# A change to a kernel

A Trainium2 kernel in raw Bass. Each change is traced through the code before it is run; then its result is given, and at the end why.

## The inputs

From the reference program:

~~~python
kernel_name = 'mk_gnn_resnorm_d1_gnn_r8_9e3543'
~~~

The reference program's inputs, by name, type and shape:

~~~text
x: float32 [384, 1024]
src: int32 [6144]
dst: int32 [6144]
edge_type_5: int32 [6144]
L0_gnn_edge_type_weights: float32 [4]
L0_gnn_wq: float32 [1024, 1024]
L0_gnn_bq: float32 [1024]
L0_gnn_wk: float32 [1024, 1024]
L0_gnn_bk: float32 [1024]
L0_gnn_wv: float32 [1024, 1024]
L0_gnn_bv: float32 [1024]
L0_gnn_wiq: float32 [1024, 1024]
L0_gnn_biq: float32 [1024]
L0_gnn_wik: float32 [1024, 1024]
L0_gnn_bik: float32 [1024]
L0_gnn_wiv: float32 [1024, 1024]
L0_gnn_biv: float32 [1024]
L0_gnn_wo: float32 [1024, 1024]
L0_gnn_bo: float32 [1024]
~~~

## The kernel

This version passes the check below. Parts that the changes do not touch are left out, as marked.

~~~python
from contextlib import ExitStack
import concourse.bass as bass
import numpy as np
from concourse import mybir
F32 = mybir.dt.float32
F32R = mybir.dt.float32r
BF16 = mybir.dt.bfloat16
FP16 = mybir.dt.float16
I32 = mybir.dt.int32
ACT = mybir.ActivationFunctionType
ALU = mybir.AluOpType
AX_X = mybir.AxisListType.X
ds = bass.ds
P = 128
N = 384
NT = N // P
F = 1024
KT = F // P
HEADS = 16
D = F // HEADS
PAIRS = HEADS // 2
HALF = 512
ETYPES = 4
LN_EPS = 1e-5
E = 6144
CHUNKS = E // P
GC = 8
GROUPS = CHUNKS // GC
GE = GC * P
PACK = 8
DH = N // PACK
RING = 4
L1_TILES = 3 * KT
IV_TILE = L1_TILES
PAIR_TILE = IV_TILE + KT
WO_TILE = PAIR_TILE + 2 * PAIRS
TILES = WO_TILE + KT
LAST_TILES = TILES - RING
SCORE_PLACES = (1, 3, 4)
LEAD = 2
POOL_COLS = 896
FIRST_COLS = 448
WARM_UP = 22
HALVES = (slice(0, HALF), slice(HALF, F))
V2_PIECES = [[(2 * n + h, HALVES[h]) for h in range(2)] for n in range(NT)]
OUT_PIECES = [[(6, HALVES[0]), (7, HALVES[1])], [(0, HALVES[0]), (1, HALVES[1])],
              [(3, HALVES[0]), (4, slice(HALF, F - HALF // 2)), (2, slice(F - HALF // 2, F))]]
NEG = -3.0e38
SCALE = 1.0 / 8.0
BITS = slice(0, DH)
CODES = slice(DH, 2 * DH)
def gnn_layer(nc, x_t, x_rows, weights, bias_cols, bias_rows, edge_weights, edge_cols, edge_rows,
              key_rows, src_rows, out):
    with ExitStack() as ctx:
        def sb(name, shape, dt):
            return ctx.enter_context(nc.sbuf_tensor(name, shape, dt))
        def sem(name):
            return ctx.enter_context(nc.semaphore(name))
# ... lines 59 to 81 left out
        def w_part(t, s, cols):
            if isinstance(t, int) and t >= LAST_TILES:
                place = slice((t - LAST_TILES) * F + cols.start, (t - LAST_TILES) * F + cols.stop)
                return h_hi_flat[:, place], h_lo_flat[:, place]
            return w_hi[:, s, cols], w_lo[:, s, cols]
        def x_raw(s):
            return v2_flat[:, 2 * N * s:2 * N * (s + 1)].rearrange("p (k n) -> p k n", k=2)
        v2_16 = v2_flat.bitcast(BF16)
        node_hot = v2_16[:, 0:NT * GE].rearrange("p (t e) -> p t e", t=NT)
        edge_hot = v2_16[:, NT * GE:2 * NT * GE].rearrange("p (c s) -> p c s", c=GC)
        keyb = probs[:, :, :].rearrange("p a b -> p (a b)")[:, 0:2 * GE].rearrange("p (s e) -> p s e", s=2)
        res_flat = res[:, :, :].rearrange("p a b -> p (a b)")
        srcb = res_flat[:, 0:GE].bitcast(FP16).rearrange("p (s e) -> p s e", s=2)
        later = res_flat[:, GE:GE + GE // 2].bitcast(BF16)
        sel, picked = (res_flat[:, GE + GE // 2 + i * N:GE + GE // 2 + (i + 1) * N].rearrange("p (c d) -> p c d", c=GC)
                       for i in range(2))
# ... lines 98 to 102 left out
        dhi, dlo3, bit, one_i, code_i, packed_i = (
            sb(n, [P, CHUNKS], I32) for n in ("dhi", "dlo3", "bit", "one_i", "code_i", "packed_i"))
        dlo = sb("dlo", [P, CHUNKS], I32)
        four = sb("four", [P, CHUNKS], F32)
        bitf, codef = sb("bitf", [P, CHUNKS], F32), sb("codef", [P, CHUNKS], F32)
# ... lines 108 to 111 left out
        node_f = sb("node_f", [P, NT], F32)
        mov = sb("mov", [P, GC, 2 * DH], BF16)
        table = sb("table", [P, NT, 2 * DH], F32)
        table_bits = sb("table_bits", [P, NT, DH], BF16)
        n_later = sb("n_later", [P, GC], F32)
        occ_i, hit = sb("occ_i", [P, GC], I32), sb("hit", [P, GC], I32)
        lose, win_bit, win_code = (sb(n, [P, GC], F32) for n in ("lose", "win_bit", "win_code"))
# ... lines 119 to 126 left out
        bank = [ctx.enter_context(nc.psum_tensor(f"bank{i}", [P, HALF], F32)) for i in range(8)]
# ... lines 128 to 130 left out
        gather_ps = bank[5][:, 0:GC * DH].rearrange("p (c d) -> p c d", c=GC)
        scatter_ps, last_scatter_ps = (b[:, 0:NT * 2 * DH].rearrange("p (t d) -> p t d", t=NT)
                                       for b in (bank[4], acc[1]))
        def v_pair(a):
            return v2[:, :, ds(a * P, P)].rearrange("p n (h d) -> p n h d", h=2)
        def v_split(vp, par):
            return vp[:, par, :, :].rearrange("p n (z d) -> p n z d", z=3)[:, :, 0:3:2, :]
# ... lines 138 to 145 left out
        x_hi_done, x_lo_done = sem("x_hi_done"), sem("x_lo_done")
# ... lines 147 to 153 left out
        at_ready, a_ready, mov_ready, table_ready = (
            sem(n) for n in ("at_ready", "a_ready", "mov_ready", "table_ready"))
        gathered, scattered = sem("gathered"), sem("scattered")
# ... lines 157 to 170 left out
        dve_step = sem("dve_step")
# ... lines 172 to 175 left out
        def _(sp):
            def first_tile(s):
                sp.dma_start(w_raw[:, s, :], weights[s, :, :]).then_inc(raw_loaded[s], 16)
            def load_tile(t, s):
                sp.wait_ge(w_hi_done, t - RING + 1)
                sp.wait_ge(w_lo_dve, t - RING + 1)
                sp.wait_ge(w_lo_pool, t - RING + 1)
                sp.dma_start(w_raw[:, s, :], weights[ds(t, 1), :, :].rearrange("a p n -> (a p) n"))\
                  .then_inc(raw_loaded[s], 16)
            def load_rows(g, slot):
                sp.dma_start(keyb[:, slot, :], key_rows[ds(g, 1), :].to_broadcast([P, GE]))\
                  .then_inc(rows_loaded, 16)
                sp.dma_start(srcb[:, slot, :], src_rows[ds(g, 1), :].to_broadcast([P, GE]))\
                  .then_inc(rows_loaded, 16)
# ... lines 190 to 203 left out
            with sp.Fori(1, GROUPS) as g:
                sp.wait_ge(rows_loaded, 32 * g)
                sp.wait_ge(mov_ready, g)
                load_rows(g, ds(g % 2, 1))
                for s in range(RING):
                    load_tile(4 * g + s, s)
            with sp.Fori(GROUPS, TILES // RING) as g:
                for s in range(RING):
                    load_tile(4 * g + s, s)
# ... lines 213 to 217 left out
            sp.wait_ge(stored, 16 * 2 * NT)
        @block.gpsimd
        def _(pool):
            nc.gpsimd.iota(iota_i[:, :], pattern=[[1, N]], base=0, channel_multiplier=0).then_inc(consts, 1)
            nc.gpsimd.iota(node_i[:, :], pattern=[[P, NT]], base=0, channel_multiplier=1).then_inc(consts, 1)
            nc.gpsimd.memset(later[:, :], 1.0).then_inc(pool_step, 1)
            nc.gpsimd.memset(ident[:, :], 0.0).then_inc(pool_step, 1)
            pool.wait_ge(pool_step, 2)
            nc.gpsimd.affine_select(out=later[:, :], in_=later[:, :], compare_op=ALU.is_gt, fill=0.0, base=0,
                                    pattern=[[1, GE]], channel_multiplier=-1).then_inc(consts, 1)
            nc.gpsimd.affine_select(out=ident[:, :], in_=ident[:, :], compare_op=ALU.not_equal, fill=1.0, base=0,
                                    pattern=[[1, P]], channel_multiplier=-1).then_inc(consts, 1)
            for t in range(LEAD):
                pool.wait_ge(w_hi_done, t + 1)
                nc.gpsimd.tensor_tensor(w_lo[:, t, 0:FIRST_COLS], w_raw[:, t, 0:FIRST_COLS],
                                        w_hi[:, t, 0:FIRST_COLS].bitcast(F32), ALU.subtract).then_inc(w_lo_pool, 1)
            pool.wait_ge(x_lo_done, 4)
            nc.gpsimd.memset(edge_hot, 0.0).then_inc(a_ready, 1)
            def low_part(t, s):
                pool.wait_ge(w_hi_done, t + 1)
                hi, lo = w_part(t, s, slice(0, POOL_COLS))
                nc.gpsimd.tensor_tensor(lo, w_raw[:, s, 0:POOL_COLS], hi.bitcast(F32), ALU.subtract)\
                    .then_inc(w_lo_pool, 1)
            def v_low(a, par):
                pool.wait_ge(vp_hi_done, a + 1)
                for n in range(NT):
                    ins = nc.gpsimd.tensor_tensor(v_split(vp_lo, par)[:, n, :, :], v_pair(a)[:, n, :, :],
                                                  v_split(vp_hi, par)[:, n, :, :].bitcast(F32), ALU.subtract)
                ins.then_inc(vp_lo_done, 1)
            with pool.Fori(0, (PAIR_TILE - IV_TILE + L1_TILES) // RING) as g:
                for s in range(RING):
                    low_part(RING * g + (s + LEAD), (s + LEAD) % RING)
            def step(j, par):
                t = PAIR_TILE + 2 * j
                s0 = (2 * par + LEAD) % RING
                if not (isinstance(j, int) and j == 0):
                    v_low(j - 1, 1 - par)
                low_part(t + LEAD, s0)
                low_part(t + LEAD + 1, s0 + 1)
            step(0, 0)
            step(1, 1)
            pool.wait_ge(res_loaded, 16)
            pool.wait_ge(bo_loaded, 16)
            for n in range(NT):
                nc.gpsimd.tensor_tensor(res[:, n, :], res[:, n, :], row[:, :], ALU.add).then_inc(res_ready, 1)
            with pool.Fori(1, PAIRS // 2) as jj:
                step(2 * jj, 0)
                step(2 * jj + 1, 1)
# ... lines 266 to 269 left out
        def _(act):
            act.dma_start(er[:, :, :], edge_rows).then_inc(edges_loaded, 16)
            act.dma_start(ec[:, :, :], edge_cols).then_inc(edges_loaded, 16)
            act.wait_ge(consts_dve, 1)
            nc.scalar.activation(std[:, 0:1], ident4[:, 0:1], ACT.Copy)
            def high_part(t, s, raws):
                act.wait_ge(raw_loaded[s], 16 * raws)
                nc.scalar.activation(w_part(t, s, slice(0, F))[0], w_raw[:, s, :], ACT.Copy).then_inc(w_hi_done, 1)
            def split(t, s, raws):
                act.wait_ge(tile_done, t - RING + 1)
                high_part(t, s, raws)
            high_part(0, 0, 1)
            for s in range(4):
                act.wait_ge(x_loaded[s], 16)
                nc.scalar.activation(x_hi[:, 2 * s:2 * s + 2, :], x_raw(s), ACT.Copy).then_inc(x_hi_done, 1)
            high_part(1, 1, 1)
            act.wait_ge(small_loaded, 32)
            act.wait_ge(consts_dve, 2)
            with act.Fori(0, L1_TILES // RING) as g:
                for s in range(RING):
                    t = RING * g + s
                    high_part(t + LEAD, (s + LEAD) % RING, g + 1 + (s + LEAD) // RING)
                    act.wait_ge(tile_done, t + 1)
                    nc.scalar.activation(h_hi[:, ds(t, 1), :].rearrange("p a n -> p (a n)"), acc[s % 2][:, 0:N],
                                         ACT.Identity, bias=bcol[:, ds(t, 1)]).then_inc(acc_hi, 1)
                    if s == 1:
                        act.wait_ge(scattered, g + 1)
                    if s in (1, 2):
                        for c in range(GC // 2 * (s - 1), GC // 2 * s):
                            ins = nc.scalar.activation(edge_hot[:, c, :], iota_h[:, :], ACT.Square,
                                                       bias=src_neg[:, ds(GC * g + c, 1)])
                        ins.then_inc(act_step, 1)
                    if s == 3:
                        for c in range(2):
                            act.wait_ge(act_step, 2 * g + 2)
                            part = edge_hot[:, GC // 2 * c:GC // 2 * (c + 1), :]
                            ins = nc.scalar.activation(part, part, ACT.Relu, bias=1.0, scale=-1.0)
                        ins.then_inc(a_ready, 1)
            nc.scalar.activation(ew_abs[:, :], ew[:, :], ACT.Abs).then_inc(act_step, 1)
            act.wait_ge(act_step, 2 * GROUPS + 1)
            nc.scalar.activation(ew_exp[:, :], ew_abs[:, :], ACT.Exp, scale=-1.0).then_inc(act_step, 1)
            act.wait_ge(act_step, 2 * GROUPS + 2)
            nc.scalar.activation(ew_ln[:, :], ew_exp[:, :], ACT.Ln, bias=1.0).then_inc(soft_a, 1)
            for t in range(IV_TILE, PAIR_TILE):
                split(t + LEAD, (t + LEAD) % RING, (t + LEAD) // RING + 1)
            def evacuate(t, u, slot, which):
                act.wait_ge(tile_done, t + 1)
                nc.scalar.activation(qk_hi[:, 2 * slot + which, :], acc[which][:, 0:N], ACT.Identity,
                                     bias=bcol[:, ds(u, 1)]).then_inc(acc_hi, 1)
            def att_high(a):
                act.wait_ge(pv_done, 2 * NT * (a + 1))
                nc.scalar.activation(att_hi[:, ds(a, 1), :].rearrange("p a n -> p (a n)"), bank[5][:, 0:N],
                                     ACT.Copy).then_inc(att_hi_done, 1)
            def v_high(a, par):
                nc.scalar.activation(v_split(vp_hi, par), v_pair(a), ACT.Copy).then_inc(vp_hi_done, 1)
            def exps(a, tiles=range(2 * NT)):
                for i in tiles:
                    act.wait_ge(masked, 2 * NT * a + (i + 1))
                    nc.scalar.activation(probs[:, i, :], probs[:, i, :], ACT.Exp, bias=neg_max[:, i:i + 1],
                                         scale=-1.0, accum_out=row_sum[:, i:i + 1]).then_inc(exp_done, 1)
            def pt_high(a, groups):
                for g in groups:
                    act.wait_ge(pt_ready, 2 * NT * a + (g + 1))
                    if g >= NT:
                        act.wait_ge(pv_done, 2 * NT * a + (g - NT + 1))
                    nc.scalar.activation(pt_hi[:, g % 3, :], pt_bank[g % 3][:, 0:N], ACT.Copy)\
                        .then_inc(pt_hi_done, 1)
            def step(j, par, first=0):
                t = PAIR_TILE + 2 * j
                a = j - 1
# ... lines 340 to 343 left out
                if attend:
                    if isinstance(j, int) and a == 0:
                        act.wait_ge(v2_ready, 2 * NT)
                        act.dma_start(res[:, :, :], x_rows).then_inc(res_loaded, 16)
                        act.dma_start(row[:, :], bias_rows[1:2, :].to_broadcast([P, F])).then_inc(bo_loaded, 16)
                    v_high(a, 1 - par)
                    if not (isinstance(j, int) and j < 2):
# ... lines 351 to 371 left out
            pt_high(a, (0, 1))
            act.wait_ge(tile_done, WO_TILE)
            for i in range(RING):
                if i == 2:
# ... lines 376 to 381 left out
            for n in range(NT):
                act.wait_ge(var_ready, n + 1)
                nc.scalar.activation(std[:, n:n + 1], mean_var[:, n, 1:2], ACT.Sqrt, bias=LN_EPS)\
                    .then_inc(std_ready, 1)
                act.wait_ge(rstd_ready, n + 1)
                right = res[:, n, HALF:F]
                nc.scalar.activation(right, right, ACT.Identity, bias=shift[:, n:n + 1], scale=rstd[:, n:n + 1])\
                    .then_inc(right_ready, 1)
        @block.vector
        def _(dve):
            steps = [0, 0]
            def then_settle(ins):
                steps[1] += 1
                ins.then_inc(dve_step, 1)
                dve.wait_ge(dve_step, steps[0] + steps[1])
            def new_part(before):
                steps[0], steps[1] = before, 0
            nc.vector.memset(ident4[:, :], 0.0).then_inc(consts_dve, 1)
            nc.vector.memset(vp_hi[:, :, :, D:2 * D].bitcast(F32), 0.0)
            nc.vector.memset(vp_lo[:, :, :, D:2 * D].bitcast(F32), 0.0).then_inc(acc_free, 2)
            nc.vector.memset(table[:, :, :], 0.0).then_inc(gathered, 1)
            nc.vector.memset(one_i[:, :], 1)
            nc.vector.memset(mov[:, :, :], 0.0).then_inc(mov_ready, 1)
            dve.wait_ge(edges_loaded, 32)
            then_settle(nc.vector.tensor_copy(er_src[:, :], er[:, 0, :]))
            nc.vector.scalar_tensor_tensor(out=er_key[:, :], in0=er[:, 0, :], scalar=float(N), in1=er[:, 1, :],
                                           op0=ALU.mult, op1=ALU.add).then_inc(edge_prep, 1)
            def low_part(t, s, cols=POOL_COLS):
                dve.wait_ge(w_hi_done, t + 1)
                hi, lo = w_part(t, s, slice(cols, F))
                nc.vector.tensor_tensor(lo, w_raw[:, s, cols:F], hi.bitcast(F32), ALU.subtract)\
                    .then_inc(w_lo_dve, 1)
            low_part(0, 0, FIRST_COLS)
            for s in range(4):
                dve.wait_ge(x_hi_done, s + 1)
                nc.vector.tensor_tensor(x_lo[:, 2 * s:2 * s + 2, :], x_raw(s),
                                        x_hi[:, 2 * s:2 * s + 2, :].bitcast(F32), ALU.subtract)\
                    .then_inc(x_lo_done, 1)
            low_part(1, 1, FIRST_COLS)
            src_i, dst_i, typ_i = ec[:, 0, :], ec[:, 1, :], ec[:, 2, :]
            nc.vector.tensor_scalar(src_neg[:, :], src_i, -1.0, None, ALU.mult)
            nc.vector.scalar_tensor_tensor(out=key[:, :], in0=src_i, scalar=float(N), in1=dst_i,
                                           op0=ALU.mult, op1=ALU.add)
            nc.vector.tensor_scalar(dhi[:, :], dst_i, 3, None, ALU.logical_shift_right)
            nc.vector.tensor_scalar(four[:, :], typ_i, 0.0, float(ETYPES), ALU.is_equal, ALU.mult)
            then_settle(nc.vector.tensor_scalar(dlo[:, :], dst_i, PACK - 1, None, ALU.bitwise_and))
            nc.vector.tensor_tensor(bit[:, :], one_i[:, :], dlo[:, :], ALU.logical_shift_left)
            nc.vector.tensor_tensor(code_i[:, :], four[:, :], typ_i, ALU.add)
            then_settle(nc.vector.tensor_scalar(dlo3[:, :], dlo[:, :], 3.0, None, ALU.mult))
            then_settle(nc.vector.tensor_tensor(packed_i[:, :], code_i[:, :], dlo3[:, :], ALU.logical_shift_left))
            nc.vector.tensor_copy(bitf[:, :], bit[:, :])
            nc.vector.tensor_copy(codef[:, :], packed_i[:, :])
            dve.wait_ge(consts, 4)
            nc.vector.tensor_copy(iota_h[:, :], iota_i[:, :]).then_inc(consts_dve, 1)
            then_settle(nc.vector.tensor_copy(node_f[:, :], node_i[:, :]))
            def one_hots_by_node(g, slot):
                dve.wait_ge(rows_loaded, 32 * g + 32)
                dve.wait_ge(gathered, g + 1)
                for t in range(NT):
                    ins = nc.vector.tensor_scalar(node_hot[:, t, :], srcb[:, slot, :].rearrange("p a e -> p (a e)"),
                                                  node_f[:, t:t + 1], None, ALU.is_equal)
                ins.then_inc(at_ready, 1)
                dve.wait_ge(mov_ready, g + 1)
                nc.vector.tensor_tensor(sel[:, :, :], iota_i[:, None, 0:DH].to_broadcast([P, GC, DH]),
                                        dhi[:, ds(GC * g, GC)].unsqueeze(2).to_broadcast([P, GC, DH]),
                                        ALU.is_equal)
            def count_later(g, slot, chunks):
                for c in chunks:
                    n = GE - P * c
                    dve.wait_ge(dve_step, steps[0] + steps[1] - 2)
                    steps[1] += 1
                    nc.vector.scalar_tensor_tensor(
                        out=unread[:, c % 3, 0:n], in0=keyb[:, slot, P * c:GE].rearrange("p a e -> p (a e)"),
                        scalar=key[:, ds(GC * g + c, 1)], in1=later[:, 0:n],
                        op0=ALU.is_equal, op1=ALU.mult, accum_out=n_later[:, c:c + 1]).then_inc(dve_step, 1)
            def choose(g):
                mine = ds(GC * g, GC)
                dve.wait_ge(gathered, g + 2)
                then_settle(nc.vector.tensor_tensor(picked[:, :, :], gather_ps, sel[:, :, :], ALU.mult))
                with nc.allow_low_precision(reason="one term of each sum is not 0, and it is an integer below 256"):
                    then_settle(nc.vector.reduce_sum(occ_i[:, :], picked[:, :, :], axis=AX_X))
                then_settle(nc.vector.tensor_tensor(hit[:, :], occ_i[:, :], bit[:, mine], ALU.bitwise_and))
                then_settle(nc.vector.tensor_tensor(lose[:, :], hit[:, :], n_later[:, :], ALU.add))
                nc.vector.scalar_tensor_tensor(out=win_bit[:, :], in0=lose[:, :], scalar=0.0, in1=bitf[:, mine],
                                               op0=ALU.is_equal, op1=ALU.mult)
                then_settle(nc.vector.scalar_tensor_tensor(out=win_code[:, :], in0=lose[:, :], scalar=0.0,
                                                           in1=codef[:, mine], op0=ALU.is_equal, op1=ALU.mult))
                nc.vector.tensor_tensor(mov[:, :, BITS], sel[:, :, :],
                                        win_bit[:, :].unsqueeze(2).to_broadcast([P, GC, DH]), ALU.mult)
                nc.vector.tensor_tensor(mov[:, :, CODES], sel[:, :, :],
                                        win_code[:, :].unsqueeze(2).to_broadcast([P, GC, DH]), ALU.mult)\
                    .then_inc(mov_ready, 1)
            def add_to_table(g, sums):
                dve.wait_ge(scattered, g + 1)
                then_settle(nc.vector.tensor_tensor(table[:, :, :], sums, table[:, :, :], ALU.add))
                nc.vector.tensor_copy(table_bits[:, :, :], table[:, :, BITS]).then_inc(table_ready, 1)
            def evacuate(t, s):
                dve.wait_ge(acc_hi, t + 1)
                nc.vector.scalar_tensor_tensor(
                    out=h_lo[:, ds(t, 1), :].rearrange("p a n -> p (a n)"), in0=acc[s % 2][:, 0:N],
                    scalar=bcol[:, ds(t, 1)],
                    in1=h_hi[:, ds(t, 1), :].rearrange("p a n -> p (a n)").bitcast(F32),
                    op0=ALU.add, op1=ALU.subtract).then_inc(acc_free, 1)
            dve.wait_ge(small_loaded, 32)
            before = steps[1]
            STEPS_PER_GROUP = 6 + GC
            with dve.Fori(0, GROUPS) as g:
                new_part(STEPS_PER_GROUP * g + before)
                t = RING * g
                slot = ds(g % 2, 1)
                low_part(t + LEAD, 2)
                one_hots_by_node(g, slot)
                count_later(g, slot, range(0, 1))
                evacuate(t, 0)
                add_to_table(g, scatter_ps)
                low_part(t + LEAD + 1, 3)
                count_later(g, slot, range(1, 3))
                evacuate(t + 1, 1)
                low_part(t + LEAD + 2, 0)
                count_later(g, slot, range(3, GC))
                evacuate(t + 2, 2)
                choose(g)
                low_part(t + LEAD + 3, 1)
                evacuate(t + 3, 3)
                assert steps[1] == STEPS_PER_GROUP
            new_part(STEPS_PER_GROUP * GROUPS + before)
            def lows(t):
                low_part(t + LEAD, (t + LEAD) % RING)
            lows(IV_TILE)
            lows(IV_TILE + 1)
            add_to_table(GROUPS, last_scatter_ps)
            then_settle(nc.vector.tensor_copy(tab_i[:, :, :], table[:, :, CODES]))
            for r in range(PACK):
                ins = nc.vector.tensor_scalar(field[:, :, :, r], tab_i[:, :, :], 3 * r, PACK - 1,
                                              ALU.logical_shift_right, ALU.bitwise_and)
            then_settle(ins)
            then_settle(nc.vector.tensor_copy(codes, field[:, :, :, :].rearrange("p t d r -> p t (d r)")))
            then_settle(nc.vector.tensor_scalar(ident4[:, :], ident[:, :], float(ETYPES), None, ALU.mult))
            for t in range(NT):
                ins = nc.vector.scalar_tensor_tensor(out=diag[:, t, :], in0=codes[:, t, t * P:(t + 1) * P],
                                                     scalar=0.0, in1=ident4[:, :], op0=ALU.is_equal,
                                                     op1=ALU.mult)
            then_settle(ins)
            for t in range(NT):
                block_t = codes[:, t, t * P:(t + 1) * P]
                ins = nc.vector.tensor_tensor(block_t, block_t, diag[:, t, :], ALU.add)
            then_settle(ins)
            lows(IV_TILE + 2)
            then_settle(nc.vector.tensor_scalar(ew_pos[:, :], ew[:, :], 0.0, None, ALU.max))
            dve.wait_ge(soft_a, 1)
            then_settle(nc.vector.tensor_tensor(soft[:, :], ew_ln[:, :], ew_pos[:, :], ALU.add))
            then_settle(nc.vector.tensor_scalar(soft[:, :], soft[:, :], 1.0 / SCALE, None, ALU.mult))
            then_settle(nc.vector.tensor_scalar(mask[:, :, :], codes, 0.0, NEG, ALU.is_equal, ALU.mult))
# ... lines 535 to 539 left out
            lows(IV_TILE + 7)
            dve.wait_ge(biv_loaded, 16)
            for n in range(NT):
                for h in range(2):
                    if 2 * n + h < 5:
                        dve.wait_ge(v2_acc, 2 * n + h + 1)
                    else:
                        dve.wait_ge(tile_done, PAIR_TILE)
                    nc.vector.tensor_tensor(v2[:, n, h * HALF:(h + 1) * HALF], bank[2 * n + h][:, :],
                                            row[:, h * HALF:(h + 1) * HALF], ALU.add).then_inc(v2_ready, 1)
            def evacuate_pair(u, slot, which):
                dve.wait_ge(acc_hi, u + 1)
                nc.vector.scalar_tensor_tensor(
                    out=qk_lo[:, 2 * slot + which, :], in0=acc[which][:, 0:N], scalar=bcol[:, ds(u, 1)],
                    in1=qk_hi[:, 2 * slot + which, :].bitcast(F32),
                    op0=ALU.add, op1=ALU.subtract).then_inc(acc_free, 1)
            def att_low(a):
                dve.wait_ge(att_hi_done, a + 1)
                nc.vector.tensor_tensor(att_lo[:, ds(a, 1), :].rearrange("p a n -> p (a n)"), bank[5][:, 0:N],
                                        att_hi[:, ds(a, 1), :].rearrange("p a n -> p (a n)").bitcast(F32),
                                        ALU.subtract).then_inc(att_lo_done, 1)
            def mask_scores(a, i):
                dve.wait_ge(scores_ready, 2 * NT * a + (i + 1))
                dve.sem_inc(scores_seen, 1)
                nc.vector.tensor_tensor_reduce(out=probs[:, i, :], in0=score_bank[i][:, 0:N], in1=mask[:, i // 2, :],
                                               scale=-SCALE, scalar=3.0e38, op0=ALU.add, op1=ALU.min,
                                               accum_out=neg_max[:, i:i + 1]).then_inc(masked, 1)
            def normalise(a, tiles):
                dve.wait_ge(exp_done, 2 * NT * a + (tiles[-1] + 1))
                cols = slice(tiles[0], tiles[-1] + 1)
                then_settle(nc.vector.reciprocal(row_inv[:, cols], row_sum[:, cols]))
                for i in tiles:
                    nc.vector.tensor_scalar(probs[:, i, :], probs[:, i, :], row_inv[:, i:i + 1], None,
                                            ALU.mult).then_inc(probs_ready, 1)
            def pt_low(a, groups):
                for g in groups:
                    dve.wait_ge(pt_hi_done, 2 * NT * a + (g + 1))
                    nc.vector.tensor_tensor(pt_lo[:, g % 3, :], pt_bank[g % 3][:, 0:N],
                                            pt_hi[:, g % 3, :].bitcast(F32), ALU.subtract)\
                        .then_inc(pt_lo_done, 1)
            def softmax(a):
                if not (isinstance(a, int) and a == 0):
                    dve.wait_ge(pt_ready, 2 * NT * a)
                mask_scores(a, 0)
                mask_scores(a, 1)
# ... lines 585 to 609 left out
            SOFTMAX_STEPS = 4
# ... lines 611 to 624 left out
            for i in range(RING):
# ... lines 626 to 630 left out
                if i == 0:
                    pt_low(a, (2, 3))
            dve.wait_ge(res_ready, NT)
            for n in range(NT):
                for i, (b, cols) in enumerate(OUT_PIECES[n]):
                    part = res[:, n, cols]
                    dve.wait_ge(y_ready, 2 * n + i + 1)
                    then_settle(nc.vector.tensor_tensor(part, bank[b][:, 0:cols.stop - cols.start], part, ALU.add))
                    ins = nc.vector.bn_stats(stats[:, n, 6 * i:6 * i + 6], part)
                then_settle(ins)
                nc.vector.bn_aggr(mean_var[:, n, :], stats[:, n, 0:6 * i + 6]).then_inc(var_ready, 1)
                dve.wait_ge(std_ready, n + 1)
                then_settle(nc.vector.reciprocal(rstd[:, n:n + 1], std[:, n:n + 1]))
                nc.vector.scalar_tensor_tensor(out=shift[:, n:n + 1], in0=mean_var[:, n, 0:1], scalar=-1.0,
# ... lines 645 to 647 left out
                nc.vector.tensor_scalar(left, left, mean_var[:, n, 0:1], rstd[:, n:n + 1],
                                        ALU.subtract, ALU.mult).then_inc(left_ready, 1)
        @block.tensor
        def _(pe):
            def tile_ready(t):
                pe.wait_ge(w_lo_dve, t + 1)
                pe.wait_ge(w_lo_pool, t + 1)
            def by_outputs(out_ps, s, k, moving_hi, moving_lo):
                cols = slice(k * P, (k + 1) * P)
                pe.matmul(out_ps, w_hi[:, s, cols], moving_hi, start=(k == 0), stop=False)
                pe.matmul(out_ps, w_hi[:, s, cols], moving_lo, start=False, stop=False)
                return pe.matmul(out_ps, w_lo[:, s, cols], moving_hi, start=False, stop=(k == KT - 1))
            def by_nodes(pieces, t, left_hi, left_lo, start, stop):
                last = []
                for i, (left, which) in enumerate(((left_hi, 0), (left_hi, 1), (left_lo, 0))):
                    for b, cols in pieces:
                        ins = pe.matmul(bank[b][:, 0:cols.stop - cols.start], left,
                                        w_part(t, t % RING, cols)[which],
                                        start=(start and i == 0), stop=(stop and i == 2))
                        if i == 2:
                            last.append(ins)
                return last
            def gather(g):
                pe.wait_ge(table_ready, g + 1)
                pe.wait_ge(at_ready, g + 1)
                for c in range(GC):
                    for t in range(NT):
                        ins = pe.matmul(gather_ps[:, c, :], node_hot[:, t, c * P:(c + 1) * P], table_bits[:, t, :],
                                        start=(t == 0), stop=(t == NT - 1))
                ins.then_inc(gathered, 1)
            def scatter(g, sums):
                pe.wait_ge(a_ready, g + 1)
                pe.wait_ge(mov_ready, g + 1)
                for t in range(NT):
                    for c in range(GC):
                        ins = pe.matmul(sums[:, t, :], edge_hot[:, c, t * P:(t + 1) * P], mov[:, c, :],
                                        start=(c == 0), stop=(c == GC - 1))
                ins.then_inc(scattered, 1)
            pe.wait_ge(consts_dve, 1)
            for i in range(WARM_UP):
                pe.matmul(acc[0][:, 0:P], ident4[:, :], ident4[:, :], start=True, stop=True)
            with pe.Fori(0, L1_TILES // RING) as g:
                for s in range(RING):
                    t = RING * g + s
                    tile_ready(t)
                    pe.wait_ge(acc_free, t + 1)
                    for k in range(KT):
                        if s == 0 and k % 2 == 0:
                            pe.wait_ge(x_lo_done, k // 2 + 1)
                        ins = by_outputs(acc[s % 2][:, 0:N], s, k, x_hi[:, k, :], x_lo[:, k, :])
                    ins.then_inc(tile_done, 1)
                    if s == 0:
                        scatter(g, scatter_ps)
                    if s == 1:
                        gather(g)
            for k in range(KT):
                t = IV_TILE + k
                tile_ready(t)
                if k == 0:
                    pe.wait_ge(acc_free, L1_TILES + 1)
                if k == KT - 1:
                    pe.wait_ge(acc_free, L1_TILES + 2)
                for n in range(NT):
                    if k == 0 and n == 2:
                        pe.wait_ge(mov_ready, GROUPS + 1)
                    cols = slice(n * P, (n + 1) * P)
                    last = by_nodes(V2_PIECES[n], t, h_hi[:, V0 + k, cols], h_lo[:, V0 + k, cols],
                                    k == 0, k == KT - 1)
                    if k == KT - 1:
                        last[0].then_inc(v2_acc, 1)
                        if n < NT - 1:
                            last[1].then_inc(v2_acc, 1)
                last[1].then_inc(tile_done, 1)
                if k == 0:
                    pe.wait_ge(acc_free, L1_TILES + 2)
                    scatter(GROUPS, last_scatter_ps)
            pe.wait_ge(table_ready, GROUPS + 1)
            def scores(a, par, b):
                q = slice(b * P, (b + 1) * P)
                if b == 2:
                    pe.wait_ge(masked, 2 * NT * a + 1)
                for n, (left, right) in enumerate(((qk_hi, qk_hi), (qk_hi, qk_lo), (qk_lo, qk_hi))):
                    for h in range(2):
                        i = 2 * b + h
                        rows = slice(h * D, (h + 1) * D)
                        ins = pe.matmul(score_bank[i][:, 0:N], left[rows, 2 * par, q], right[rows, 2 * par + 1, :],
                                        start=(n == 0), stop=(n == 2))
                        if n == 2:
                            ins.then_inc(scores_ready, 1)
            def transposes(a, g):
                h, m = divmod(g, NT)
                pe.wait_ge(probs_ready, 2 * NT * a + (2 * NT - 1 + h))
                for b in range(NT):
                    ins = pe.transpose(pt_bank[g % 3][:, b * P:(b + 1) * P],
                                       probs[:, 2 * b + h, m * P:(m + 1) * P], ident[:, :])
                ins.then_inc(pt_ready, 1)
            def values(a, par, g):
                h, m = divmod(g, NT)
                if g == 0:
                    pe.wait_ge(vp_lo_done, a + 1)
                    if not (isinstance(a, int) and a == 0):
                        pe.wait_ge(att_lo_done, a)
                pe.wait_ge(pt_lo_done, 2 * NT * a + (g + 1))
                cols = slice(h * D, h * D + 2 * D)
                for n, (left, right) in enumerate(((vp_hi, pt_hi), (vp_hi, pt_lo), (vp_lo, pt_hi))):
                    ins = pe.matmul(bank[5][:, 0:N], left[:, par, m, cols], right[:, g % 3, :],
                                    start=(g == 0 and n == 0), stop=(g == 2 * NT - 1 and n == 2))
                ins.then_inc(pv_done, 1)
            def step(j, par):
# ... lines 757 to 760 left out
                for which in range(2):
                    tile_ready(t + which)
                    pe.wait_ge(acc_free, L1_TILES + 2 * j + (which + 1))
                    for k in range(KT):
                        ins = by_outputs(acc[which][:, 0:N], 2 * par + which, k, h_hi[:, which * KT + k, :],
# ... lines 766 to 770 left out
                        if which == 0:
# ... lines 772 to 775 left out
                            if k == 1:
                                pe.wait_ge(acc_free, L1_TILES + 2 + 2 * j)
                                if isinstance(a, int) and a == 0:
                                    pe.wait_ge(v2_ready, 2 * NT)
# ... lines 780 to 788 left out
            with pe.Fori(1, PAIRS // 2) as jj:
                step(2 * jj, 0)
                step(2 * jj + 1, 1)
            def project(n, k, pieces=slice(None)):
                if n == 0:
                    tile_ready(WO_TILE + k)
                    pe.wait_ge(att_lo_done, k + 1)
                cols = slice(n * P, (n + 1) * P)
                return by_nodes(OUT_PIECES[n][pieces], WO_TILE + k, att_hi[:, k, cols], att_lo[:, k, cols],
                                k == 0, k == KT - 1)
            a = PAIRS - 1
            values(a - 1, 0, 2 * NT - 2)
            values(a - 1, 0, 2 * NT - 1)
            pe.wait_ge(acc_free, L1_TILES + 2 + 2 * PAIRS)
            for k in range(NT):
                scores(a, 1, k)
# ... lines 805 to 834 left out
_OUT = (N, F)
def kernel(x, src, dst, edge_type_5, L0_gnn_edge_type_weights, L0_gnn_wq, L0_gnn_bq, L0_gnn_wk, L0_gnn_bk,
# ... lines 837 to 840 left out
    def by_out(w):
        return np.asarray(w).reshape(KT, P, KT, P).transpose(0, 3, 2, 1).reshape(KT, P, F)
    def by_in(w):
        return np.asarray(w).T.reshape(KT, P, F)
# ... lines 845 to 864 left out
    args = [nc.dram_tensor(n, v.shape, mybir.dt.from_np(v.dtype), kind="ExternalInput").ap()
            for n, v in arrays.items()]
    key_rows = nc.dram_tensor("key_rows", (GROUPS, GE), F32, kind="Internal").ap()
    src_rows = nc.dram_tensor("src_rows", (GROUPS, GE), FP16, kind="Internal").ap()
    out = nc.dram_tensor("out", _OUT, F32, kind="ExternalOutput").ap()
# ... lines 870 to 873 left out
~~~

## The check

Each version is built for the chip and then run in the instruction-level simulator with its race detector on. The run must end, and the outputs must be finite and agree with the reference within bounds. A version can fail by a data race, a semaphore race, a deadlock, NaN or inf, wrong values, a read of memory that it has not written, or a refusal by the build. The simulator fills memory that was never written with NaN and refuses most reads of bytes that still belong to an earlier tile.

## Change 1, to the kernel above

~~~diff
--- before.py
+++ after.py
@@ -231,8 +231,6 @@
                 pool.wait_ge(w_hi_done, t + 1)
                 nc.gpsimd.tensor_tensor(w_lo[:, t, 0:FIRST_COLS], w_raw[:, t, 0:FIRST_COLS],
                                         w_hi[:, t, 0:FIRST_COLS].bitcast(F32), ALU.subtract).then_inc(w_lo_pool, 1)
-            pool.wait_ge(x_lo_done, 4)
-            nc.gpsimd.memset(edge_hot, 0.0).then_inc(a_ready, 1)
             def low_part(t, s):
                 pool.wait_ge(w_hi_done, t + 1)
                 hi, lo = w_part(t, s, slice(0, POOL_COLS))
@@ -285,7 +283,7 @@
             high_part(1, 1, 1)
             act.wait_ge(small_loaded, 32)
             act.wait_ge(consts_dve, 2)
-            with act.Fori(0, L1_TILES // RING) as g:
+            def group(g, first=False):
                 for s in range(RING):
                     t = RING * g + s
                     high_part(t + LEAD, (s + LEAD) % RING, g + 1 + (s + LEAD) // RING)
@@ -293,7 +291,10 @@
                     nc.scalar.activation(h_hi[:, ds(t, 1), :].rearrange("p a n -> p (a n)"), acc[s % 2][:, 0:N],
                                          ACT.Identity, bias=bcol[:, ds(t, 1)]).then_inc(acc_hi, 1)
                     if s == 1:
-                        act.wait_ge(scattered, g + 1)
+                        if first:
+                            act.wait_ge(x_lo_done, 4)
+                        else:
+                            act.wait_ge(scattered, g)
                     if s in (1, 2):
                         for c in range(GC // 2 * (s - 1), GC // 2 * s):
                             ins = nc.scalar.activation(edge_hot[:, c, :], iota_h[:, :], ACT.Square,
@@ -305,6 +306,9 @@
                             part = edge_hot[:, GC // 2 * c:GC // 2 * (c + 1), :]
                             ins = nc.scalar.activation(part, part, ACT.Relu, bias=1.0, scale=-1.0)
                         ins.then_inc(a_ready, 1)
+            group(0, first=True)
+            with act.Fori(1, GROUPS) as g:
+                group(g)
             nc.scalar.activation(ew_abs[:, :], ew[:, :], ACT.Abs).then_inc(act_step, 1)
             act.wait_ge(act_step, 2 * GROUPS + 1)
             nc.scalar.activation(ew_exp[:, :], ew_abs[:, :], ACT.Exp, scale=-1.0).then_inc(act_step, 1)
@@ -400,8 +404,7 @@
             nc.vector.memset(vp_hi[:, :, :, D:2 * D].bitcast(F32), 0.0)
             nc.vector.memset(vp_lo[:, :, :, D:2 * D].bitcast(F32), 0.0).then_inc(acc_free, 2)
             nc.vector.memset(table[:, :, :], 0.0).then_inc(gathered, 1)
-            nc.vector.memset(one_i[:, :], 1)
-            nc.vector.memset(mov[:, :, :], 0.0).then_inc(mov_ready, 1)
+            nc.vector.memset(one_i[:, :], 1).then_inc(mov_ready, 1)
             dve.wait_ge(edges_loaded, 32)
             then_settle(nc.vector.tensor_copy(er_src[:, :], er[:, 0, :]))
             nc.vector.scalar_tensor_tensor(out=er_key[:, :], in0=er[:, 0, :], scalar=float(N), in1=er[:, 1, :],
@@ -434,14 +437,16 @@
             dve.wait_ge(consts, 4)
             nc.vector.tensor_copy(iota_h[:, :], iota_i[:, :]).then_inc(consts_dve, 1)
             then_settle(nc.vector.tensor_copy(node_f[:, :], node_i[:, :]))
-            def one_hots_by_node(g, slot):
+            def one_hots_by_node(g, slot, first=False):
                 dve.wait_ge(rows_loaded, 32 * g + 32)
-                dve.wait_ge(gathered, g + 1)
-                for t in range(NT):
-                    ins = nc.vector.tensor_scalar(node_hot[:, t, :], srcb[:, slot, :].rearrange("p a e -> p (a e)"),
-                                                  node_f[:, t:t + 1], None, ALU.is_equal)
-                ins.then_inc(at_ready, 1)
-                dve.wait_ge(mov_ready, g + 1)
+                if not first:
+                    dve.wait_ge(gathered, g)
+                    for t in range(NT):
+                        ins = nc.vector.tensor_scalar(node_hot[:, t, :],
+                                                      srcb[:, slot, :].rearrange("p a e -> p (a e)"),
+                                                      node_f[:, t:t + 1], None, ALU.is_equal)
+                    ins.then_inc(at_ready, 1)
+                    dve.wait_ge(mov_ready, g + 1)
                 nc.vector.tensor_tensor(sel[:, :, :], iota_i[:, None, 0:DH].to_broadcast([P, GC, DH]),
                                         dhi[:, ds(GC * g, GC)].unsqueeze(2).to_broadcast([P, GC, DH]),
                                         ALU.is_equal)
@@ -454,17 +459,20 @@
                         out=unread[:, c % 3, 0:n], in0=keyb[:, slot, P * c:GE].rearrange("p a e -> p (a e)"),
                         scalar=key[:, ds(GC * g + c, 1)], in1=later[:, 0:n],
                         op0=ALU.is_equal, op1=ALU.mult, accum_out=n_later[:, c:c + 1]).then_inc(dve_step, 1)
-            def choose(g):
+            def choose(g, first=False):
                 mine = ds(GC * g, GC)
-                dve.wait_ge(gathered, g + 2)
-                then_settle(nc.vector.tensor_tensor(picked[:, :, :], gather_ps, sel[:, :, :], ALU.mult))
-                with nc.allow_low_precision(reason="one term of each sum is not 0, and it is an integer below 256"):
-                    then_settle(nc.vector.reduce_sum(occ_i[:, :], picked[:, :, :], axis=AX_X))
-                then_settle(nc.vector.tensor_tensor(hit[:, :], occ_i[:, :], bit[:, mine], ALU.bitwise_and))
-                then_settle(nc.vector.tensor_tensor(lose[:, :], hit[:, :], n_later[:, :], ALU.add))
-                nc.vector.scalar_tensor_tensor(out=win_bit[:, :], in0=lose[:, :], scalar=0.0, in1=bitf[:, mine],
+                lost = n_later
+                if not first:
+                    dve.wait_ge(gathered, g + 1)
+                    then_settle(nc.vector.tensor_tensor(picked[:, :, :], gather_ps, sel[:, :, :], ALU.mult))
+                    with nc.allow_low_precision(reason="one term of each sum counts, an integer below 256"):
+                        then_settle(nc.vector.reduce_sum(occ_i[:, :], picked[:, :, :], axis=AX_X))
+                    then_settle(nc.vector.tensor_tensor(hit[:, :], occ_i[:, :], bit[:, mine], ALU.bitwise_and))
+                    lost = lose
+                    then_settle(nc.vector.tensor_tensor(lost[:, :], hit[:, :], n_later[:, :], ALU.add))
+                nc.vector.scalar_tensor_tensor(out=win_bit[:, :], in0=lost[:, :], scalar=0.0, in1=bitf[:, mine],
                                                op0=ALU.is_equal, op1=ALU.mult)
-                then_settle(nc.vector.scalar_tensor_tensor(out=win_code[:, :], in0=lose[:, :], scalar=0.0,
+                then_settle(nc.vector.scalar_tensor_tensor(out=win_code[:, :], in0=lost[:, :], scalar=0.0,
                                                            in1=codef[:, mine], op0=ALU.is_equal, op1=ALU.mult))
                 nc.vector.tensor_tensor(mov[:, :, BITS], sel[:, :, :],
                                         win_bit[:, :].unsqueeze(2).to_broadcast([P, GC, DH]), ALU.mult)
@@ -472,7 +480,7 @@
                                         win_code[:, :].unsqueeze(2).to_broadcast([P, GC, DH]), ALU.mult)\
                     .then_inc(mov_ready, 1)
             def add_to_table(g, sums):
-                dve.wait_ge(scattered, g + 1)
+                dve.wait_ge(scattered, g)
                 then_settle(nc.vector.tensor_tensor(table[:, :, :], sums, table[:, :, :], ALU.add))
                 nc.vector.tensor_copy(table_bits[:, :, :], table[:, :, BITS]).then_inc(table_ready, 1)
             def evacuate(t, s):
@@ -483,28 +491,31 @@
                     in1=h_hi[:, ds(t, 1), :].rearrange("p a n -> p (a n)").bitcast(F32),
                     op0=ALU.add, op1=ALU.subtract).then_inc(acc_free, 1)
             dve.wait_ge(small_loaded, 32)
-            before = steps[1]
-            STEPS_PER_GROUP = 6 + GC
-            with dve.Fori(0, GROUPS) as g:
-                new_part(STEPS_PER_GROUP * g + before)
+            def group(g, slot, first=False):
                 t = RING * g
-                slot = ds(g % 2, 1)
+                one_hots_by_node(g, slot, first)
                 low_part(t + LEAD, 2)
-                one_hots_by_node(g, slot)
                 count_later(g, slot, range(0, 1))
                 evacuate(t, 0)
-                add_to_table(g, scatter_ps)
+                if not first:
+                    add_to_table(g, scatter_ps)
                 low_part(t + LEAD + 1, 3)
                 count_later(g, slot, range(1, 3))
                 evacuate(t + 1, 1)
                 low_part(t + LEAD + 2, 0)
                 count_later(g, slot, range(3, GC))
                 evacuate(t + 2, 2)
-                choose(g)
+                choose(g, first)
                 low_part(t + LEAD + 3, 1)
                 evacuate(t + 3, 3)
+            group(0, ds(0, 1), first=True)
+            before = steps[1]
+            STEPS_PER_GROUP = 6 + GC
+            with dve.Fori(1, GROUPS) as g:
+                new_part(STEPS_PER_GROUP * g + (before - STEPS_PER_GROUP))
+                group(g, ds(g % 2, 1))
                 assert steps[1] == STEPS_PER_GROUP
-            new_part(STEPS_PER_GROUP * GROUPS + before)
+            new_part(STEPS_PER_GROUP * (GROUPS - 1) + before)
             def lows(t):
                 low_part(t + LEAD, (t + LEAD) % RING)
             lows(IV_TILE)
@@ -668,15 +679,15 @@
                             last.append(ins)
                 return last
             def gather(g):
-                pe.wait_ge(table_ready, g + 1)
-                pe.wait_ge(at_ready, g + 1)
+                pe.wait_ge(table_ready, g)
+                pe.wait_ge(at_ready, g)
                 for c in range(GC):
                     for t in range(NT):
                         ins = pe.matmul(gather_ps[:, c, :], node_hot[:, t, c * P:(c + 1) * P], table_bits[:, t, :],
                                         start=(t == 0), stop=(t == NT - 1))
                 ins.then_inc(gathered, 1)
             def scatter(g, sums):
-                pe.wait_ge(a_ready, g + 1)
+                pe.wait_ge(a_ready, g)
                 pe.wait_ge(mov_ready, g + 1)
                 for t in range(NT):
                     for c in range(GC):
@@ -686,20 +697,23 @@
             pe.wait_ge(consts_dve, 1)
             for i in range(WARM_UP):
                 pe.matmul(acc[0][:, 0:P], ident4[:, :], ident4[:, :], start=True, stop=True)
-            with pe.Fori(0, L1_TILES // RING) as g:
+            def group(g, first=False):
                 for s in range(RING):
                     t = RING * g + s
                     tile_ready(t)
                     pe.wait_ge(acc_free, t + 1)
                     for k in range(KT):
-                        if s == 0 and k % 2 == 0:
+                        if first and s == 0 and k % 2 == 0:
                             pe.wait_ge(x_lo_done, k // 2 + 1)
                         ins = by_outputs(acc[s % 2][:, 0:N], s, k, x_hi[:, k, :], x_lo[:, k, :])
                     ins.then_inc(tile_done, 1)
-                    if s == 0:
+                    if s == 0 and not first:
                         scatter(g, scatter_ps)
-                    if s == 1:
+                    if s == 1 and not first:
                         gather(g)
+            group(0, first=True)
+            with pe.Fori(1, GROUPS) as g:
+                group(g)
             for k in range(KT):
                 t = IV_TILE + k
                 tile_ready(t)
@@ -721,7 +735,7 @@
                 if k == 0:
                     pe.wait_ge(acc_free, L1_TILES + 2)
                     scatter(GROUPS, last_scatter_ps)
-            pe.wait_ge(table_ready, GROUPS + 1)
+            pe.wait_ge(table_ready, GROUPS)
             def scores(a, par, b):
                 q = slice(b * P, (b + 1) * P)
                 if b == 2:
~~~

### Trace

1. The diff in order:
 - Pool: drops `pool.wait_ge(x_lo_done, 4)` and the `edge_hot` memset that gave `a_ready` 1.
 - ACT: the loop becomes `group`, peeled at 0. At s == 1 the wait is now `x_lo_done` 4 (first) or `scattered` g.
 - DVE start: the `mov` memset goes, and `one_i` carries `mov_ready`.
 - `one_hots_by_node`: the first trip skips `node_hot`, `at_ready` and two waits. `gathered` is now g.
 - `choose`: the first trip skips `picked`, `occ_i`, `hit`, `lose` and their settles, and reads `n_later` directly.
 - `add_to_table`: waits `scattered` g, skipped at 0.
 - DVE loop: peeled, `one_hots_by_node` moved ahead of `low_part`, and the step base changed.
 - PE: `gather`'s counts and `scatter`'s `a_ready` count drop by one, group 0 is peeled without them, and the final `table_ready` wait is GROUPS.

2. Constants: CHUNKS = 48, GC = 8, GROUPS = 6, L1_TILES = 24, so L1_TILES // RING = 6 and the peeled loops cover groups 0 to 5. GE = 1024, NT*GE = 3072.

3. Does anything read `edge_hot` without the memset? Group 0 on ACT writes all eight chunks with Square and Relu, then raises `a_ready` to 1. The first reader is `scatter(1)`, which waits `a_ready` 1. Trip g = 3 reads group 2's data after `a_ready` 3. `scatter(6)` waits 6, and six increments exist. `edge_hot` overlays the raw x in `v2_flat`; the wait on `x_lo_done` 4 covers the DVE reads, and each of those followed its `x_hi_done`, so the ACT reads are finished too. Covered.

4. Does the overwrite of `edge_hot` wait for its reader? ACT in group g waits `scattered` g. `scatter(1)` is the first increment, so group 1 waits for the scatter that read group 0. Group 5 waits 5, from `scatter(5)`. The counts match.

5. `mov` without its memset: `choose(0)` writes `BITS` and `CODES`, together 0 to 2*DH, which is the whole row. It raises `mov_ready` to 2, and `scatter(1)` waits 2. The last scatter waits 7 = 1 + 6. SP's `mov_ready` g for rows g still means that `choose(g - 2)` is done, so slot g % 2 is free. Fine.

6. Gather chain: the `table` memset gives `gathered` 1. DVE group 1 waits 1, writes `node_hot`, and raises `at_ready` to 1; `add_to_table(1)` waits `scattered` 1 and raises `table_ready` to 1. `gather(1)` waits for both and gives `gathered` 2; `choose(1)` waits 2. Group 2 waits `gathered` 2 before rewriting `node_hot`. At g = 5, `gather(5)` gives 6 and `choose(5)` waits 6. The final `add_to_table(6)` gives `table_ready` 6, which PE waits for. No off-by-one.

7. Can the moved `one_hots_by_node` deadlock? It stands before `low_part(4g + 2)`. It needs rows g, which SP issues after `mov_ready` g and after tile 4g - 1 was issued; that tile needs only lows through tile 4g - 5, long done. It needs `gathered` g from PE group g - 1, whose tiles 4g - 4 and 4g - 3 had their lows done earlier. Its own `mov_ready` g + 1 comes from `choose(g - 1)`. PE's tile 4g needs `w_lo_dve` 4g + 1, given in the previous group. No cycle shows. SP's first row loads are in omitted lines, and nothing printed ties them to tile 2's low part.

8. PSUM: `scatter_ps` is rewritten by `scatter(g)` after `mov_ready` g + 1, behind `add_to_table(g - 1)` on DVE. `gather_ps` is rewritten after `table_ready` g, behind the settled read in `choose(g - 1)`. Both are ordered.

9. Step counts: a full group has one settle in `add_to_table`, five in `choose` (picked, occ, hit, lose, win_code) and eight in `count_later`: 14 = 6 + GC, so the assert holds. `before` is taken after group 0, and the base at g = 1 is 14 + before - 14 = before. At the end it is 14*5 + before. Correct.

10. The removed settles in `choose(0)`: what orders the read of `n_later`? Formerly `then_settle` on `picked` waited for every `dve_step` so far, hence for all eight `accum_out` writes, before `lose` read `n_later`. Now `win_bit` reads `lost = n_later` first thing. Let S be the steps before c = 0. `count_later` runs `dve.wait_ge(dve_step, steps[0] + steps[1] - 2)` before its increment, so c = 7 waits S + 7 - 2 = S + 5, which proves c = 0 to 4 complete. Chunks 5, 6 and 7 write `n_later[:, 5:8]` with no later wait on `dve_step`.

11. Does something between c = 7 and `win_bit` close this? Only `evacuate(2, 2)` stands there, with `dve.wait_ge(acc_hi, 3)`. `acc_hi` 3 comes from ACT after `tile_done` 3. PE's tile 2 needs `w_lo_dve` 3 and `acc_free` 3. The former comes from `low_part(2, 2)`, and the latter from the two initial increments plus `evacuate(0)`, all issued before c = 5. So that wait can be met with c = 5 to 7 unfinished. The evacuation's own increment goes to `acc_free`, which DVE never waits for. No transitive path exists.

12. Does queue order on one engine suffice? The Trainium skill warns that the drain after a Vector op does not make a same-engine read-after-write safe, and that a small statistic can be read stale without a semaphore. It also reports that one intervening op removed the stale read in measurement, and the evacuation is such an op on silicon. That is not a semaphore ordering, though. The kernel's own `unread` ring of three waits for chunk c - 3 before reusing its slot, despite two ops in between: its author orders Vector accesses by semaphore even across intervening instructions. A detector that goes by semaphores finds writes to `n_later[:, 5:8]` and the `win_bit` read unordered.

13. Neighbours: `win_code` also reads `n_later`, equally uncovered. `sel`, written early in group 0, is read by the `mov` products after `win_code` settles. The group 1 rewrite of `n_later` comes after that settle. In full groups the `picked` settle still covers `n_later`.

14. Weighing: the renumbered semaphores balance and the skipped gather is arithmetically right, because the table is empty for group 0. The fault is the missing settle between the last three counts and `win_bit` in `choose(0, first=True)`. It is absent on every schedule, so a race report is expected before any value comparison. Data values would probably be right, which leaves some chance only if same-engine pairs are not checked.

Verdict before the run: it fails with a data race (chance of passing: 8 in 100).

### Result

The version failed with a data race.

~~~text
RaceCondition: Single-core race (core 0)
READ(n_later) without proper synchronization with prior op WRITE(n_later) which is DVE instruction #38, but this READ is only synchronized with DVE instructions through #37.
Prior Instruction I-960 : DVE TensorScalarPtr wait:S[dve_step]>=8 out=[dt.uint8@res_set+11264:[[12288, 128], [1, 384]], dt.float32@n_later_set+5:[[8, 128], [1, 1]]] in=[dt.float32@probs_set+640:[[2304, 128], [1, 384]], dt.float32@key_set+5:[[48, 128], [1, 1]], dt.bfloat16@res_set+2048:[[6144, 128], [1, 384]]] op0=AluOpType.is_equal reverse0=False op1=AluOpType.mult reverse1=False apply_transpose=False is_tensor_scalar_addr=False is_scalar_tensor_tensor=True is_tensor_tensor_scan=False negate_second_output=False  update:S[dve_step]++1
Current Instruction I-967 : DVE TensorScalarPtr out=[dt.float32@win_bit_set:[[8, 128], [1, 8]]] in=[dt.float32@n_later_set:[[8, 128], [1, 8]], 0, dt.float32@bitf_set:[[48, 128], [1, 8]]] op0=AluOpType.is_equal reverse0=False op1=AluOpType.mult reverse1=False apply_transpose=False is_tensor_scalar_addr=False is_scalar_tensor_tensor=True is_tensor_tensor_scan=False negate_second_output=False 
~~~

## Trying a fix

Steps 10 and 11 found it: the WRITE is chunk c = 5 (`n_later_set+5`, `wait:S[dve_step]>=8`, so S = 5), and the READ is `win_bit` in `choose(0, first=True)`, synchronized only through DVE #37. A wait for all 13 `dve_step` increments before that read supplies the order for `win_bit` and `win_code`.

~~~diff
--- before.py
+++ after.py
@@ -463,4 +463,6 @@
                 mine = ds(GC * g, GC)
                 lost = n_later
+                if first:
+                    dve.wait_ge(dve_step, steps[0] + steps[1])
                 if not first:
                     dve.wait_ge(gathered, g + 1)
~~~

The wait asks for 5 + 8 = 13 increments, all issued earlier on DVE, so it cannot deadlock and covers all eight `accum_out` writes. It adds no increment, so `before` and the assert of 14 steps stay as they are. The run had already passed the first row wait. What remains is a second fault in groups 1 to 5 or behind left-out lines; the printed semaphore counts balance there, so a pass is likely. Chance of passing: 90 in 100.

The patched version passed the check.

The pass confirms that waiting for all 13 steps before `win_bit` removes the reported race, and that no further fault shows in the check; the patched version was not run on a chip. The patch cures the fault, and keeps the peel and the skipped gather. The same wait could stand just before `choose(g, first)`, for the first trip only.

## Why change 1 failed

The deciding rule, that program order on DVE does not count as synchronization, comes from the message. Before the change, the settle on `picked` protected these reads: it was the first wait in `choose` for every `dve_step` so far. The Trainium skill agrees that a Vector read-after-write needs a semaphore, but measured that one intervening op removes the stale read. The evacuation is such an op, so harm on a chip is unclear.

The trace in hindsight. The forecast of a data race was right, and for the real cause. Steps 10 and 11 decided it, and both hold. The result settles the doubt left in step 14, whether same-engine pairs are checked: on DVE they are, even with other ops in between. The patched version keeps the renumbered semaphores and passes, which supports steps 3 to 9. Step 7 rested partly on left-out SP lines, and said so.

To carry over. When a change drops a block, as the peeled first trip does here, list the waits inside it and check which earlier accesses they also covered, those of the same engine included. Here a lagging wait, `steps[0] + steps[1] - 2`, left the last three `accum_out` writes to a settle that the peel removed.
